# A change to a kernel

A Trainium2 kernel in raw Bass. Each change is traced through the code before it is run; then its result is given, and at the end why.

## The inputs

From the reference program:

~~~python
kernel_name = 'mk_xattn_ffn_d4_seqx_r4_4cb540'
~~~

The reference program's inputs, by name, type and shape:

~~~text
x: float32 [4, 512, 256]
ctx_1024: float32 [4, 512, 256]
mask_Bx1xSxS2_ik1: int32 [4, 1, 512, 512]
L0_xattn_Wq: float32 [256, 256]
L0_xattn_Wk: float32 [256, 256]
L0_xattn_Wv: float32 [256, 256]
L0_ffn_wqkv: float32 [2, 256, 1536]
L0_ffn_q_scale: float32 [2, 64]
L0_ffn_k_scale: float32 [2, 64]
L0_ffn_wo: float32 [2, 512, 256]
L0_ffn_ln_g: float32 [2, 256]
L0_ffn_ln_b: float32 [2, 256]
L0_ffn_w1: float32 [2, 256, 1364]
L0_ffn_b1: float32 [2, 1364]
L0_ffn_w2: float32 [2, 682, 256]
L0_ffn_b2: float32 [2, 256]
L1_xattn_Wq: float32 [256, 256]
L1_xattn_bq: float32 [256]
L1_xattn_Wk: float32 [256, 256]
L1_xattn_bk: float32 [256]
L1_xattn_Wv: float32 [256, 256]
L1_xattn_bv: float32 [256]
L1_xattn_Wo: float32 [256, 256]
L1_ffn_gate_W: float32 [8, 256]
L1_ffn_w1_e: float32 [8, 256, 1024]
L1_ffn_w3_e: float32 [8, 256, 1024]
L1_ffn_w2_e: float32 [8, 1024, 256]
L1_ffn_w1_s: float32 [8, 256, 128]
L1_ffn_w3_s: float32 [8, 256, 128]
L1_ffn_w2_s: float32 [8, 128, 256]
L2_xattn_Wq: float32 [256, 512]
L2_xattn_Wk: float32 [256, 512]
L2_xattn_Wv: float32 [256, 512]
L2_xattn_Wo: float32 [512, 256]
L2_xattn_bo: float32 [256]
L2_ffn_router_w: float32 [8, 256]
L2_ffn_experts_bias: float32 [8]
L2_ffn_w1: float32 [8, 256, 512]
L2_ffn_w3: float32 [8, 256, 512]
L2_ffn_w2: float32 [8, 512, 256]
L2_ffn_sw1: float32 [1, 256, 512]
L2_ffn_sw3: float32 [1, 256, 512]
L2_ffn_sw2: float32 [1, 512, 256]
L3_xattn_Wq: float32 [256, 256]
L3_xattn_bq: float32 [256]
L3_xattn_Wk: float32 [256, 256]
L3_xattn_bk: float32 [256]
L3_xattn_Wv: float32 [256, 256]
L3_xattn_bv: float32 [256]
L3_ffn_Wg: float32 [256, 8]
L3_ffn_W_in: float32 [8, 256, 1024]
L3_ffn_W_out: float32 [8, 512, 256]
~~~

## The kernel

This version passes the check below. Parts that the changes do not touch are left out, as marked.

~~~python
from collections import namedtuple
from contextlib import ExitStack, contextmanager
import numpy as np
# ... lines 4 to 9 stand in the diff
AX = mybir.AxisListType
P = 128
B, N, D = 4, 512, 256
TOK = B * N
NT = N // P
TT = TOK // P
DC = D // P
BANK = 512
EPS = 1e-5
HID = 682
HC = -(-HID // P)
E = 8
TS = 256
ROUTED = (2 * TOK + E * (TS - 1)) // TS
# ... lines 24 to 30 stand in the diff
        sems = [es.enter_context(nc.semaphore(f"{tag}_{n}")) for n in names]
        with nc.Block() as block:
            yield [block] + sems
        for s in sems:
            nc.sync.sem_clear(s)
        nc.all_engine_barrier()
class Names:
    def __init__(self):
# ... lines 39 to 42 left out
def load_stage(nc, names, pairs):
    with stage(nc, names.next("load"), "landed") as (block, landed):
        @block.sync
        def _(sp):
            for dst, src in pairs:
                sp.dma_start(dst, src).then_inc(landed, 16)
            sp.wait_ge(landed, 16 * len(pairs))
# ... lines 50 to 60 left out
def layer_norm(nc, names, ident, X, XN, XNT):
    tag = names.next("ln")
    with ExitStack() as es:
# ... lines 64 to 68 left out
        turned = [es.enter_context(nc.psum_tensor(f"{tag}_turned{c}", [P, N], F32)) for c in range(DC)]
        with stage(nc, tag, "eps_set", "stats_done", "moments_done", "std_done", "rstd_done", "normed", "transposed") as (
                block, eps_set, stats_done, moments_done, std_done, rstd_done, normed, transposed):
            @block.vector
            def _(dve):
                nc.vector.memset(eps[:], EPS).then_inc(eps_set, 1)
                for t in range(NT):
                    nc.vector.bn_stats(stats[:, t, :], X[:, t, :]).then_inc(stats_done, 1)
# ... lines 77 to 83 left out
                for t in range(NT):
                    nc.vector.tensor_scalar(XN[:, t, :], X[:, t, :], mv[:, t, 0:1], rstd[:, t:t + 1],
                                            ALU.subtract, ALU.mult).then_inc(normed, 1)
# ... lines 87 to 97 left out
            if XNT is not None:
                @block.tensor
                def _(pe):
                    for c in range(DC):
                        for t in range(NT):
                            pe.wait_ge(normed, t + 1)
                            last = nc.tensor.transpose(turned[c][:, t * P:(t + 1) * P],
                                                       XN[:, t, c * P:(c + 1) * P], ident[:])
                        last.then_inc(transposed, 1)
Job = namedtuple("Job", "dst terms turns relu scale bias add", defaults=((), (), False, 1.0, None, False))
def products(nc, names, ident, jobs):
    tag = names.next("prod")
    on_dve, nth, count = [], [], [0, 0]
# ... lines 111 to 115 left out
    with ExitStack() as es:
        banks = [es.enter_context(nc.psum_tensor(f"{tag}_bank{i}", [P, BANK], F32)) for i in range(8)]
        with stage(nc, tag, "filled", "emptied_by_act", "emptied_by_dve") as (
                block, filled, emptied_by_act, emptied_by_dve):
            def bank(j):
                rows, cols = jobs[j].dst.shape[0], jobs[j].dst.shape[-1]
                return banks[j % 8][0:rows, 0:cols]
            @block.tensor
            def _(pe):
                for j, job in enumerate(jobs):
                    if j >= 8:
                        pe.wait_ge(emptied_by_dve if on_dve[j - 8] else emptied_by_act, nth[j - 8])
                    for i, (lhsT, rhs) in enumerate(job.terms):
                        last = nc.tensor.matmul(bank(j), lhsT, rhs, start=(i == 0), stop=(i == len(job.terms) - 1))
                    for i, src in enumerate(job.turns):
                        last = nc.tensor.transpose(banks[j % 8][:, i * P:(i + 1) * P], src, ident[:])
                    last.then_inc(filled, 1)
# ... lines 133 to 140 left out
            def _(dve):
                for j, job in enumerate(jobs):
                    if on_dve[j]:
                        dve.wait_ge(filled, j + 1)
                        if job.add:
                            ins = nc.vector.tensor_tensor(job.dst, bank(j), job.dst, ALU.add)
                        elif job.bias is not None:
                            ins = nc.vector.tensor_scalar(job.dst, bank(j), job.bias, job.scale, ALU.add, ALU.mult)
                        elif job.relu:
                            ins = nc.vector.tensor_scalar(job.dst, bank(j), job.scale, 0.0, ALU.mult, ALU.max)
                        elif job.scale != 1.0:
                            ins = nc.vector.tensor_scalar(job.dst, bank(j), job.scale, None, ALU.mult)
                        else:
                            ins = nc.vector.tensor_copy(job.dst, bank(j))
                        ins.then_inc(emptied_by_dve, 1)
Unit = namedtuple("Unit", "terms n lo mask qt head")
Group = namedtuple("Group", "heads outputs parts")
def mask_queries(nc, pool, q_masked, source, head_mask, target, heads, per_group):
    for h in range(heads):
        nc.gpsimd.tensor_scalar(target[:, h, :], source[:, h // per_group, :],
                                head_mask[:, h % per_group:h % per_group + 1], 1.0,
                                ALU.mult, ALU.mult).then_inc(q_masked, 1)
def softmax_attention(nc, names, ident, units, groups, V, outT, row_sum, masking=None):
# ... lines 164 to 181 left out
    with ExitStack() as es:
        def sb(name, shape):
            return es.enter_context(nc.sbuf_tensor(f"{tag}_{name}", shape, F32))
        def ps(name):
            return es.enter_context(nc.psum_tensor(f"{tag}_{name}", [P, BANK], F32))
        S = [ps(f"S{i}") for i in range(3)]
        PT = [ps(f"PT{i}") for i in range(3)]
        O = [ps(f"O{i}") for i in range(2)]
# ... lines 190 to 193 left out
        with stage(nc, tag, "q_masked", "scores_ready", "mask_added", "max_ready", "probs_ready", "turned", "evac_act",
# ... lines 195 to 212 left out
            def _(pe):
                for step in range(steps):
                    i = step
                    if i < U:
# ... lines 217 to 221 left out
                        for k, (lhsT, rhs) in enumerate(u.terms):
                            ins = nc.tensor.matmul(S[i % 3][:, 0:u.n], lhsT, rhs,
                                                   start=(k == 0), stop=(k == len(u.terms) - 1))
                        ins.then_inc(scores_ready, 1)
                    i = step - 2
                    if 0 <= i < U:
# ... lines 228 to 230 left out
                        for k in range(units[i].n // P):
                            ins = nc.tensor.transpose(PT[i % 3][:, k * P:(k + 1) * P],
                                                      probs[:, i % 3, k * P:(k + 1) * P], ident[:])
                        ins.then_inc(turned, 1)
                    for g, k in part_at.get(step, ()):
                        group = groups[g]
                        if k == 0:
# ... lines 238 to 240 left out
                            if g >= 2:
                                pe.wait_ge(out_copied, g - 1)
                        (q0, q1), tiles = group.parts[k]
                        for kt in tiles:
                            for o, row, (v0, v1), h in group.outputs:
                                slot = (g % 2) * slots + group.heads.index(h)
                                ins = nc.tensor.matmul(O[o % 2][row:row + v1 - v0, q0:q1], V[:, kt, v0:v1],
# ... lines 248 to 250 left out
                        if k == len(group.parts) - 1:
                            ins.then_inc(pv_done, 1)
            def copy_out(eng_copy, g):
                outs = sorted({o for o, *_ in groups[g].outputs})
                for o in outs:
                    ins = eng_copy(outT[:, o, :], O[o % 2][:])
                return ins
            @block.scalar
            def _(act):
                for step in range(steps):
                    i = step
                    if i < U:
                        u = units[i]
                        act.wait_ge(max_ready, i + 1)
                        if i >= 3:
                            act.wait_ge(turned, i - 2)
# ... lines 267 to 270 left out
                    if 0 <= i < U and i % 2:
                        act.wait_ge(turned, i + 1)
# ... lines 273 to 310 left out
def scale_heads(nc, names, ident, outT, tiles, row_sum, heads, dv, stride, out, residual):
    tag = names.next("scale")
    with ExitStack() as es:
        T = [es.enter_context(nc.psum_tensor(f"{tag}_T{t}", [P, BANK], F32)) for t in range(NT)]
        inv = es.enter_context(nc.sbuf_tensor(f"{tag}_inv", [P, NT, heads], F32))
        with stage(nc, tag, "turned", "inverted", "scaled") as (block, turned, inverted, scaled):
            @block.tensor
            def _(pe):
                for t in range(NT):
                    for c in range(tiles):
                        ins = nc.tensor.transpose(T[t][:, c * P:(c + 1) * P], outT[:, c, t * P:(t + 1) * P], ident[:])
# ... lines 322 to 335 left out
def silu_attention(nc, names, qm, kT, V, mask, outT, masking, heads=16, per_group=8, slot=32):
# ... lines 337 to 340 left out
    RING, SRING = 12, 5
    with ExitStack() as es:
        S = [es.enter_context(nc.psum_tensor(f"{tag}_S{i}", [P, N], F32)) for i in range(SRING)]
        O = [es.enter_context(nc.psum_tensor(f"{tag}_O{i}", [P, BANK], F32)) for i in range(2)]
        A = es.enter_context(nc.sbuf_tensor(f"{tag}_A", [P, 3, N], F32))
        W = es.enter_context(nc.sbuf_tensor(f"{tag}_W", [P, RING, N], F32))
        with stage(nc, tag, "q_masked", "scores_ready", "silu_done", "masked", "pv_done", "out_copied") as (
# ... lines 348 to 352 left out
            def _(pe):
                for step in range(U + 7):
# ... lines 355 to 364 left out
                    if 0 <= i < U and i % 4 == 3:
# ... lines 366 to 369 left out
                        for j in range(4):
                            h = 4 * g + j
                            ins = nc.tensor.matmul(O[g % 2][j * slot:(j + 1) * slot, :],
# ... lines 373 to 406 left out
def head_major_jobs(dst, xT, weight, groups, relu=False, scale=1.0, bias=None):
# ... lines 408 to 424 left out
def qkv_rope(nc, names, ident, HT, wqkv, table_c, table_s, qT, kT, V):
    tag = names.next("rope")
    H, DH = 8, 64
    R = DH // 2
    HH = 2 * H
    W = HH * DH
    with ExitStack() as es:
        def sb(name, shape):
            return es.enter_context(nc.sbuf_tensor(f"{tag}_{name}", shape, F32))
        QK = [es.enter_context(nc.psum_tensor(f"{tag}_QK{i}", [P, W], F32)) for i in range(3)]
        VB = es.enter_context(nc.psum_tensor(f"{tag}_VB", [P, BANK], F32))
        TR = es.enter_context(nc.psum_tensor(f"{tag}_TR", [P, BANK], F32))
# ... lines 437 to 444 left out
        with stage(nc, tag, "qk_ready", "v_ready", "v_copied", "squared", "summed", "rooted", "clipped", "inverted",
# ... lines 446 to 451 left out
            def _(pe):
                for step in range(NT + 2):
                    t = step
                    if t < NT:
                        if t >= 3:
                            pe.wait_ge(scaled, t - 2)
                        for n in range(3):
# ... lines 459 to 461 left out
                            for c in range(DC):
                                ins = nc.tensor.matmul(bank, HT[:, c, t * P:(t + 1) * P],
# ... lines 464 to 468 left out
                    if t >= 0:
                        pe.wait_ge(roped, t + 1)
                        for z in range(2):
                            if 2 * t + z:
                                pe.wait_ge(turned_copied, 2 * t + z)
                            for c in range(4):
                                ins = nc.tensor.transpose(TR[:, c * P:(c + 1) * P],
# ... lines 476 to 498 left out
            def _(dve):
# ... lines 500 to 509 left out
                for t in range(NT):
# ... lines 511 to 525 left out
                    for lo in (0, R):
                        for z in range(2):
                            nc.vector.tensor_tensor(heads(rot[:, t % 2, :])[:, z, :, lo:lo + R],
                                                    heads(unit[:, t % 2, :])[:, z, :, R - lo:DH - lo],
                                                    table_s[:, t, z, lo:lo + R].unsqueeze(1).to_broadcast([P, H, R]),
                                                    ALU.mult).then_inc(rot_done, 1)
# ... lines 532 to 535 left out
            def _(pool):
                for t in range(NT):
                    pool.wait_ge(scaled, t + 1)
                    if t >= 2:
                        pool.wait_ge(turned, 2 * (t - 1))
                    for z in range(2):
                        tab = table_c[:, t, z, :].unsqueeze(1).to_broadcast([P, H, DH])
                        nc.gpsimd.tensor_tensor(heads(out[:, t % 2, :])[:, z], heads(unit[:, t % 2, :])[:, z], tab,
                                                ALU.mult).then_inc(straight, 1)
def norm_shifted(nc, names, mean_mat, HT, HN, gain, shift):
    tag = names.next("nsh")
    with ExitStack() as es:
        MU = es.enter_context(nc.psum_tensor(f"{tag}_mu", [P, N], F32))
        VAR = es.enter_context(nc.psum_tensor(f"{tag}_var", [P, N], F32))
        dev = es.enter_context(nc.sbuf_tensor(f"{tag}_dev", [P, DC, N], F32))
        sq = es.enter_context(nc.sbuf_tensor(f"{tag}_sq", [P, DC, N], F32))
        std = es.enter_context(nc.sbuf_tensor(f"{tag}_std", [P, N], F32))
        eps = es.enter_context(nc.sbuf_tensor(f"{tag}_eps", [P, 1], F32))
        with stage(nc, tag, "mean_ready", "dev_ready", "squared", "var_ready", "std_ready", "inverted", "scaled",
# ... lines 555 to 557 left out
            def _(pe):
                for c in range(DC):
                    ins = nc.tensor.matmul(MU[:], mean_mat[:], HT[:, c, 0:N], start=(c == 0), stop=(c == DC - 1))
                ins.then_inc(mean_ready, 1)
                for c in range(DC):
                    pe.wait_ge(squared, c + 1)
                    ins = nc.tensor.matmul(VAR[:], mean_mat[:], sq[:, c, :], start=(c == 0), stop=(c == DC - 1))
                ins.then_inc(var_ready, 1)
            @block.vector
            def _(dve):
                nc.vector.memset(eps[:], EPS).then_inc(eps_set, 1)
                dve.wait_ge(mean_ready, 1)
                for c in range(DC):
                    nc.vector.tensor_tensor(dev[:, c, :], HT[:, c, 0:N], MU[:], ALU.subtract).then_inc(dev_ready, 1)
# ... lines 572 to 575 left out
                for c in range(DC):
                    nc.vector.tensor_tensor(sq[:, c, :], dev[:, c, :], std[:], ALU.mult).then_inc(scaled, 1)
# ... lines 578 to 589 left out
def gated_mlp(nc, names, HN, w1, b1a, b1g, w2, ones_row, b2_row, hidden, Y):
    tag = names.next("mlp")
    with ExitStack() as es:
        G = [es.enter_context(nc.psum_tensor(f"{tag}_G{i}", [P, N], F32)) for i in range(3)]
        A = [es.enter_context(nc.psum_tensor(f"{tag}_A{i}", [P, N], F32)) for i in range(3)]
        O = [es.enter_context(nc.psum_tensor(f"{tag}_O{i}", [P, BANK], F32)) for i in range(2)]
        gate = es.enter_context(nc.sbuf_tensor(f"{tag}_gate", [P, 2, N], F32))
        with stage(nc, tag, "pair_ready", "gate_ready", "hidden_ready", "out_ready", "added") as (
                block, pair_ready, gate_ready, hidden_ready, out_ready, added):
            rows = [min(P, HID - f * P) for f in range(HC)]
            @block.tensor
            def _(pe):
                for f, m in enumerate(rows):
                    if f >= 3:
                        pe.wait_ge(hidden_ready, f - 2)
                    for bank, lo in ((G[f % 3], HID + f * P), (A[f % 3], f * P)):
                        for c in range(DC):
                            ins = nc.tensor.matmul(bank[0:m, :], w1[:, c, lo:lo + m], HN[:, c, :],
                                                   start=(c == 0), stop=(c == DC - 1))
                    ins.then_inc(pair_ready, 1)
                for t in range(NT):
                    if t == 0:
                        pe.wait_ge(hidden_ready, HC)
# ... lines 613 to 618 left out
                    nc.tensor.matmul(o, ones_row, b2_row, start=False, stop=True).then_inc(out_ready, 1)
            @block.scalar
            def _(act):
                for f, m in enumerate(rows):
                    act.wait_ge(pair_ready, f + 1)
                    if f >= 2:
                        act.wait_ge(hidden_ready, f - 1)
                    nc.scalar.activation(gate[0:m, f % 2, :], G[f % 3][0:m, :], ACT.Gelu,
                                         bias=b1g[0:m, f:f + 1]).then_inc(gate_ready, 1)
            @block.vector
            def _(dve):
                for f, m in enumerate(rows):
                    dve.wait_ge(gate_ready, f + 1)
                    nc.vector.scalar_tensor_tensor(hidden[0:m, f, :], A[f % 3][0:m, :], b1a[0:m, f:f + 1],
                                                   gate[0:m, f % 2, :], ALU.add, ALU.mult).then_inc(hidden_ready, 1)
                for t in range(NT):
                    dve.wait_ge(out_ready, t + 1)
                    nc.vector.tensor_tensor(Y[:, t, :], Y[:, t, :], O[t % 2][:, 0:D], ALU.add).then_inc(added, 1)
def route(nc, names, C, moe, logits, bias_bc, slot, gate, tile_expert, XN_all, xs, zeroed, first):
    tag = names.next("route")
    TE = TT * E
    with ExitStack() as es:
        def sb(name, shape):
            return es.enter_context(nc.sbuf_tensor(f"{tag}_{name}", shape, F32))
# ... lines 643 to 665 left out
        with stage(nc, tag, "stored", "chain", "shifted", "expo_done", "selected", "counted") as (
# ... lines 667 to 669 left out
            def _(sp):
                if first:
                    sp.wait_ge(zeroed, 16)
                if moe.shared:
                    sp.dma_start(xs[0:TOK, :].rearrange("(t p) d -> p t d", p=P), XN_all[:]).then_inc(stored, 16)
                    sp.wait_ge(stored, 16)
# ... lines 676 to 685 left out
            def _(dve):
                done = [0]
                def link(ins):
                    done[0] += 1
                    ins.then_inc(chain, 1)
# ... lines 691 to 701 left out
                v.sem_inc(shifted, 1)
# ... lines 703 to 714 left out
                v.sem_inc(selected, 1)
# ... lines 716 to 753 left out
                link(v.tensor_tensor(tcmp[:], count.unsqueeze(2).to_broadcast([P, E, E]),
                                     C["tile_steps"].unsqueeze(1).to_broadcast([P, E, E]), ALU.is_gt))
                link(v.tensor_reduce(tiles[:], tcmp[:], AX.X, ALU.add))
                link(v.tensor_tensor(tcmp[:], tiles[:].unsqueeze(1).to_broadcast([P, E, E]), C["before"], ALU.mult))
                link(v.tensor_reduce(start_t[:], tcmp[:], AX.X, ALU.add))
                link(v.tensor_tensor(end_t[:], start_t[:], tiles[:], ALU.add))
                link(v.tensor_scalar(start_t[:], start_t[:], float(TS), None, ALU.mult))
                for c in range(2):
                    link(v.tensor_tensor(work[:, c], sel[:, c], start_t[:].unsqueeze(1).to_broadcast([P, TT, E]),
                                         ALU.mult))
                link(v.tensor_reduce(place[:], work[:], AX.X, ALU.add))
                link(v.tensor_tensor(place[:], place[:], loc[:], ALU.add))
                link(v.tensor_scalar(slot, place[:], float(SHARED * TS), None, ALU.add))
                link(v.memset(te[:], float(E)))
                link(v.tensor_tensor(tecmp[:], end_t[:].unsqueeze(1).to_broadcast([P, ROUTED, E]),
                                     C["tile_ids"].unsqueeze(2).to_broadcast([P, ROUTED, E]), ALU.is_le))
                link(v.tensor_reduce(te[:, SHARED:], tecmp[:], AX.X, ALU.add))
                link(v.tensor_scalar(te[:, SHARED:], te[:, SHARED:], float(E - 1), None, ALU.min))
                link(v.tensor_copy(tile_expert, te[:]))
# ... lines 773 to 778 stand in the diff
    assert TILES == 2 * PAIRS + 1
# ... lines 780 to 921 stand in the diff
                tile(PAIRS, 0, True)
def combine(nc, names, moe, X_all, os_, slot, gate, dst, gathered, before):
    tag = names.next("comb")
    G = len(gathered)
    with ExitStack() as es:
        S = es.enter_context(nc.sbuf_tensor(f"{tag}_S", [P, TT, D], F32))
        R = es.enter_context(nc.sbuf_tensor(f"{tag}_R", [P, G, 2, D], F32))
        with stage(nc, tag, "landed", "added", "row_done", "stored") as (block, landed, added, row_done, stored):
            @block.sync
            def _(sp):
                if moe.shared:
                    sp.dma_start(S[:], os_[0:TOK, :].rearrange("(t p) d -> p t d", p=P)).then_inc(landed, 16)
                if dst is not None:
                    for k in range(NT):
                        sp.wait_ge(row_done, NT * (k + 1))
                        sp.dma_start(dst[k * N:(k + 1) * N, :].rearrange("(t p) d -> p t d", p=P),
                                     X_all[:, NT * k:NT * (k + 1), :]).then_inc(stored, 16)
                    sp.wait_ge(stored, 16 * NT)
# ... lines 940 to 949 left out
            def _(dve):
                done = 0
                if moe.shared:
                    dve.wait_ge(landed, 16)
                for t in range(TT):
# ... lines 955 to 958 left out
                    for k, (row, g) in enumerate(terms):
                        ins = nc.vector.scalar_tensor_tensor(X_all[:, t, :], row, g, X_all[:, t, :],
                                                             ALU.mult, ALU.add)
                        if k < len(terms) - 1:
                            done += 1
                            ins.then_inc(added, 1)
                            dve.wait_ge(added, done)
                    ins.then_inc(row_done, 1)
def program(nc, A, out, stop):
    names = Names()
    xs = nc.dram_tensor("xs", [(ROUTED + SHARED) * TS, D], F32, kind="Internal").ap()
    os_ = nc.dram_tensor("os", [(ROUTED + SHARED) * TS, D], F32, kind="Internal").ap()
    with ExitStack() as outer:
        def sbo(name, shape, dt=F32):
            return outer.enter_context(nc.sbuf_tensor(name, shape, dt))
# ... lines 974 to 976 left out
        tile_expert = sbo("tile_expert", [P, SHARED + ROUTED], I32)
# ... lines 978 to 988 left out
        ident = C["ident"]
# ... lines 990 to 993 left out
        with stage(nc, "zero", "set") as (block, zeros_set):
# ... lines 995 to 998 left out
            def _(sp):
                sp.wait_ge(zeros_set, 1)
                each = ROUTED * TS // P
                sp.dma_start(xs[TOK:, :].rearrange("(p t) d -> p t d", p=P),
                             zeros[:].unsqueeze(1).to_broadcast([P, each, D])).then_inc(zeroed, 16)
# ... lines 1004 to 1011 left out
        def batch_phase(weights, work, body):
            with ExitStack() as es:
                W = {n: es.enter_context(nc.sbuf_tensor(names.next("w_" + n), list(A[n].shape), F32)) for n in weights}
# ... lines 1015 to 1023 left out
        def l0_cross(b, W, T):
            fetch(b, T)
            layer_norm(nc, names, ident, T["X"], T["XN"], T["XNT"])
            V = T["V"]
# ... lines 1028 to 1048 left out
        with ExitStack() as es:
            W = {n: es.enter_context(nc.sbuf_tensor("w0_" + n, list(A["f_" + n].shape[1:]), F32)) for n in ffn_weights}
# ... lines 1051 to 1056 left out
            with nc.Fori(0, 2) as depth:
                pairs = []
                for n in ffn_weights:
                    dst, src = W[n][:], A["f_" + n]
                    if len(dst.shape) == 3:
                        dst = dst.rearrange("p a b -> p (a b)")
# ... lines 1063 to 1075 left out
                with nc.Fori(0, B) as b:
                    Y, HT, V = T["Y"], T["HT"], T["V"]
# ... lines 1078 to 1114 left out
        def experts(moe, bias_bc, dst):
            n = len(moes_done)
            route(nc, names, C, moe, logits, bias_bc, slot[:], gate[:], tile_expert[:], Y_all, xs, zeroed, n == 0)
            expert_tiles(nc, names, ident, moe, xs, os_, tile_expert, Y_all, slot, scattered, n * 2 * TT * 16)
            combine(nc, names, moe, X_all, os_, slot, gate, dst, gathered, n * 2 * TT // len(gathered) * 16)
            moes_done.append(moe)
        base = {"X": tok, "XN": tok, "XNT": wid, "ctxT": wid, "LG": ([P, NT, E], F32)}
        def l1_cross(b, W, T):
            with stage(nc, names.next("mask"), "unused") as (block, _unused):
                @block.sync
                def _(sp):
                    sp.dma_start(T["mask_int"][:].rearrange("p k q -> p (k q)"),
                                 A["maskT"][bass.ds(b, 1)].rearrange("o p f -> (o p) f")).then_inc(mask_landed, 16)
                @block.vector
                def _(dve):
                    nc.vector.tensor_tensor(T["X"][:], element(X_all, b), element(Y_all, b), ALU.add)
# ... lines 1131 to 1135 left out
            V = T["V"]
# ... lines 1137 to 1141 left out
            with stage(nc, names.next("mask"), "unused") as (block, _unused):
# ... lines 1143 to 1148 left out
            silu_attention(nc, names, T["qm"], T["kT"], V, T["mask"], T["ONT"],
                           (T["qT"], C["head_mask"], T["qm"], 16, 8))
            products(nc, names, ident, out_projection_jobs(T["ONT"], 4, W["L1_xattn_Wo"], T["X"], None, None))
            router_tail(b, T, W["L1_ffn_gate_W"])
        batch_phase(["L1_xattn_Wq", "L1_xattn_bq", "L1_xattn_Wk", "L1_xattn_bk", "L1_xattn_Wv", "L1_xattn_bv",
                     "L1_xattn_Wo", "L1_ffn_gate_W"],
                    dict(base, qT=wid, kT=wid, V=quad, ONT=quad, qm=([P, 16, N], F32), mask_int=([P, NT, N], I32), mask=quad),
# ... lines 1156 to 1162 stand in the diff
        def l2_cross(b, W, T):
            fetch(b, T)
            layer_norm(nc, names, ident, T["X"], T["XN"], T["XNT"])
            V = T["V"]
            products(nc, names, ident,
                     head_major_jobs(T["qT"], T["XNT"], W["L2_xattn_Wq"], 4, scale=0.125)
                     + head_major_jobs(T["kT"], T["ctxT"], W["L2_xattn_Wk"], 4)
# ... lines 1170 to 1179 left out
            products(nc, names, ident, out_projection_jobs(T["ONT"], 4, W["L2_xattn_Wo"], T["X"], ones_row,
                                                           W["L2_xattn_bo"][0:1, :]))
            router_tail(b, T, W["L2_ffn_router_w"])
        batch_phase(["L2_xattn_Wq", "L2_xattn_Wk", "L2_xattn_Wv", "L2_xattn_Wo", "L2_xattn_bo", "L2_ffn_router_w"],
                    dict(base, qT=quad, kT=quad, V=quad, ON=quad, ONT=quad, qm=([P, 8, N], F32),
                         row_sum=([P, NT, 8], F32)), l2_cross)
        if stop == 4:
            return finish()
# ... lines 1188 to 1194 stand in the diff
        def l3_cross(b, W, T):
            fetch(b, T)
            layer_norm(nc, names, ident, T["X"], T["XN"], T["XNT"])
            V = T["V"]
            products(nc, names, ident,
                     head_major_jobs(T["qT"], T["XNT"], W["L3_xattn_Wq"], DC, scale=0.0625, bias=W["L3_xattn_bq"])
                     + head_major_jobs(T["kT"], T["ctxT"], W["L3_xattn_Wk"], DC, bias=W["L3_xattn_bk"])
                     + token_major_jobs(lambda t: V[:, t, 0:D], T["ctxT"], W["L3_xattn_Wv"], 0, D,
                                        ones_row=ones_row, bias_row=W["L3_xattn_bv"][0:1, :]))
            units = [Unit([(T["qT"][:, c, qt * P:(qt + 1) * P], T["kT"][:, c, :]) for c in range(DC)], N, 0, None,
                          qt, 0) for qt in range(NT)]
            groups = [full_group([0], [(c, 0, (c * P, (c + 1) * P), 0) for c in range(DC)])]
            softmax_attention(nc, names, ident, units, groups, V, T["ONT"], T["row_sum"])
            scale_heads(nc, names, ident, T["ONT"], DC, T["row_sum"], 1, D, D, T["XN"], T["X"])
            router_tail(b, T, W["L3_ffn_Wg"])
        batch_phase(["L3_xattn_Wq", "L3_xattn_bq", "L3_xattn_Wk", "L3_xattn_bk", "L3_xattn_Wv", "L3_xattn_bv",
                     "L3_ffn_Wg"],
# ... lines 1212 to 1218 stand in the diff
    p = np.arange(P)
    pos = (np.arange(NT)[None, :] * P + p[:, None]).astype(np.float32)
    half = np.arange(0, 64, 2, dtype=np.float32)
    inv_freq = (np.float32(1.0) / np.float32(10000.0) ** (half / np.float32(64))).astype(np.float32)
    freqs = (pos[..., None] * inv_freq).astype(np.float32).astype(np.float64)
    freqs = np.concatenate([freqs, freqs], -1)
    base = (half.astype(np.float64) + 0.4 * 64) / (1.4 * 64)
    scale = base[None, None, :] ** ((pos[..., None].astype(np.float64) - N // 2) / 64.0)
    scale = np.concatenate([scale, scale], -1)
    sign = np.where(np.arange(64) < 32, -1.0, 1.0)
    rope_c = np.stack([np.cos(freqs) * scale * 8.0, np.cos(freqs) / scale], 2)
    rope_s = np.stack([np.sin(freqs) * scale * 8.0 * sign, np.sin(freqs) / scale * sign], 2)
# ... lines 1231 to 1233 left out
    tabs = {
        "ident": np.eye(P), "ones": np.ones((P, P)), "upper": (p[:, None] < p[None, :]),
        "mean": np.full((P, P), 1.0 / D), "mask": np.concatenate([prev, own], 1),
# ... lines 1237 to 1243 left out
    return np.concatenate([np.asarray(tabs[n], np.float32).reshape(P, k) for n, k in CONSTS], 1)
def rows(w):
# ... lines 1246 to 1255 left out
def layout(i):
    i = {k: np.asarray(v) for k, v in i.items()}
    A = {"consts": constants(), "x": i["x"].reshape(TOK, D)}
# ... lines 1259 to 1277 left out
        A[n] = i[n].reshape(1, D)
    A["L1_ffn_gate_W"] = rows(i["L1_ffn_gate_W"].T)
    A["L2_ffn_router_w"] = rows(i["L2_ffn_router_w"].T)
    A["L3_ffn_Wg"] = rows(i["L3_ffn_Wg"])
    A["L2_ffn_experts_bias"] = i["L2_ffn_experts_bias"].reshape(1, E)
    f = {n: i["L0_ffn_" + n] for n in ("wqkv", "q_scale", "k_scale", "wo", "ln_g", "ln_b", "w1", "b1", "w2", "b2")}
    def padded(v, n):
        out = np.zeros((n,) + v.shape[1:], v.dtype)
        out[:v.shape[0]] = v
        return out
    A["f_wqkv"] = np.stack([rows(w) for w in f["wqkv"]])
    A["f_wo"] = np.stack([rows(w) for w in f["wo"]])
    A["f_w1"] = np.stack([rows(w) for w in f["w1"]])
    A["f_w2"] = np.stack([rows(padded(w, HC * P)) for w in f["w2"]])
    A["f_b1a"] = np.stack([column(padded(v[:HID], HC * P)) for v in f["b1"]])
    A["f_b1g"] = np.stack([column(padded(v[HID:], HC * P)) for v in f["b1"]])
    A["f_b2"] = f["b2"].reshape(2, 1, D)
    A["f_ln_g"] = np.stack([column(v) for v in f["ln_g"]])
    A["f_ln_b"] = np.stack([column(v) for v in f["ln_b"]])
    qk = np.stack([f["q_scale"], f["k_scale"]], 1)
    swapped = np.concatenate([qk[..., 32:], qk[..., :32]], -1)
# ... lines 1299 to 1318 stand in the diff
def kernel(**inputs):
    import concourse.bacc as _bacc
    from concourse.bass_utils import run_bass_kernel_spmd as _run
    nc = _bacc.Bacc("TRN2", target_bir_lowering=False, num_devices=1)
    arrays, aps = {}, {}
    for name, a in layout(inputs).items():
        arrays["in_" + name] = a
        aps[name] = nc.dram_tensor("in_" + name, a.shape, mybir.dt.from_np(a.dtype), kind="ExternalInput").ap()
    out = nc.dram_tensor("out_x", (TOK, D), F32, kind="ExternalOutput").ap()
    program(nc, aps, out, STOP)
    r = _run(nc, [arrays], core_ids=[0])
    return r.results[0]["out_x"].reshape(B, N, D)
~~~

## The check

Each version is built for the chip and then run in the instruction-level simulator with its race detector on. The run must end, and the outputs must be finite and agree with the reference within bounds. A version can fail by a data race, a semaphore race, a deadlock, NaN or inf, wrong values, a read of memory that it has not written, or a refusal by the build. The simulator fills memory that was never written with NaN and refuses most reads of bytes that still belong to an earlier tile.

## Change 1, to the kernel above

~~~diff
--- before.py
+++ after.py
@@ -4,6 +4,7 @@
 import concourse.bass as bass
 from concourse import mybir
 F32 = mybir.dt.float32
+F32R = mybir.dt.float32r
 I32 = mybir.dt.int32
 ALU = mybir.AluOpType
 ACT = mybir.ActivationFunctionType
@@ -24,7 +25,7 @@
 SHARED = TOK // TS
 CAPACITY = 640
 NEG = -1.0e30
-Moe = namedtuple("Moe", "gates hidden func shared w13 w2 own_scale shared_scale")
+Moe = namedtuple("Moe", "gates hidden func shared weights own_scale shared_scale")
 @contextmanager
 def stage(nc, tag, *names):
     with ExitStack() as es:
@@ -773,6 +774,8 @@
 def expert_tiles(nc, names, ident, moe, xs, os_, tile_expert, XN_all, slot, scattered, before):
     tag = names.next("exp")
     NF = moe.hidden // P
+    W13 = 2 * DC * P
+    QUARTERS, PER = 4, NF // 4
     BASE = 0 if moe.shared else SHARED
     TILES = ROUTED + SHARED - BASE
     PAIRS = TILES // 2
@@ -780,142 +783,214 @@
     HALF = TS // P
     RING, ORING = 4, 2
     assert NF % RING == 0
+    SCATTERS = TT // SHARED
     with ExitStack() as es:
-        def sb(name, shape):
-            return es.enter_context(nc.sbuf_tensor(f"{tag}_{name}", shape, F32))
+        def sb(name, shape, dtype=F32):
+            return es.enter_context(nc.sbuf_tensor(f"{tag}_{name}", shape, dtype))
         def ps(name):
             return es.enter_context(nc.psum_tensor(f"{tag}_{name}", [P, BANK], F32))
-        w13 = [sb(f"w13_{u}", [P, 2, DC, moe.hidden]) for u in range(2)]
-        w2 = [sb(f"w2_{u}", [P, NF, D]) for u in range(2)]
-        X = [sb(f"X{u}", [P, HALF, D]) for u in range(2)]
-        XT = [sb(f"XT{u}", [P, DC, TS]) for u in range(2)]
-        hidden = [sb(f"hidden{u}", [P, NF, TS]) for u in range(2)]
+        raw = sb("raw", [P, NF, W13 + D])
+        w_high = [sb(f"w_high{u}", [P, NF, W13 + D], F32R) for u in range(2)]
+        w_low = [sb(f"w_low{u}", [P, NF, W13 + D], F32R) for u in range(2)]
+        X = sb("X", [P, HALF, D])
+        x_high = sb("x_high", [P, DC, TS], F32R)
+        x_low = sb("x_low", [P, DC, TS], F32R)
+        h_high = sb("h_high", [P, NF, TS], F32R)
+        h_low = sb("h_low", [P, NF, TS], F32R)
         gated = sb("gated", [P, 2, TS])
-        Y = [sb(f"Y{u}", [P, HALF, D]) for u in range(2)]
+        hidden = sb("hidden", [P, 2, TS])
+        Y = sb("Y", [P, HALF, D])
         turned = ps("turned")
         H = [ps(f"H{i}") for i in range(RING)]
         O = [ps(f"O{i}") for i in range(ORING)]
-        names_ = ["weights0", "weights1", "rows0", "rows1", "rows_turned", "turned_copied", "pair_ready", "gate_ready",
-                  "hidden_ready", "out_ready", "out_copied", "stored0", "stored1"]
-        with stage(nc, tag, *names_) as (block, weights0, weights1, rows0, rows1, rows_turned, turned_copied,
-                                         pair_ready, gate_ready, hidden_ready, out_ready, out_copied,
-                                         stored0, stored1):
-            weights, rows, stored = (weights0, weights1), (rows0, rows1), (stored0, stored1)
+        names_ = ["raw0", "raw1", "raw2", "raw3", "rows_landed", "stored",
+                  "weights_rounded", "w13_split", "w2_split", "rows_turned", "rows_rounded", "rows_split", "pair_ready", "gate_ready",
+                  "hidden_ready", "hidden_split", "out_ready", "out_copied"]
+        with stage(nc, tag, *names_) as (block, raw0, raw1, raw2, raw3, rows_landed, stored,
+                                         weights_rounded, w13_split, w2_split, rows_turned, rows_rounded, rows_split,
+                                         pair_ready, gate_ready, hidden_ready, hidden_split, out_ready, out_copied):
+            landed = (raw0, raw1, raw2, raw3)
             @block.sync
             def _(sp):
-                def load(i, u):
-                    e = sp.value_load(tile_expert[0:1, bass.ds(BASE + i, 1)], min_val=0,
-                                      max_val=E if moe.shared else E - 1)
-                    sp.dma_start(X[u][:], xs[bass.ds((BASE + i) * TS, TS), :].rearrange("(s p) d -> p s d", p=P))\
-                        .then_inc(rows[u], 16)
-                    sp.dma_start(w13[u][:].rearrange("p a c f -> p (a c f)"),
-                                 moe.w13[bass.ds(e, 1)].rearrange("o p f -> (o p) f")).then_inc(weights[u], 16)
-                    sp.dma_start(w2[u][:].rearrange("p k d -> p (k d)"),
-                                 moe.w2[bass.ds(e, 1)].rearrange("o p f -> (o p) f")).then_inc(weights[u], 16)
-                def store(i, u):
+                def expert(i):
+                    return sp.value_load(tile_expert[0:1, bass.ds(BASE + i, 1)], min_val=0,
+                                         max_val=E if moe.shared else E - 1)
+                def load_rows(i):
+                    sp.dma_start(X[:], xs[bass.ds((BASE + i) * TS, TS), :].rearrange("(s p) d -> p s d", p=P))\
+                        .then_inc(rows_landed, 16)
+                def load_quarter(e, q):
+                    n = PER * (W13 + D)
+                    sp.dma_start(raw[:, q * PER:(q + 1) * PER, :].rearrange("p f n -> p (f n)"),
+                                 moe.weights[bass.ds(e, 1), :, q * n:(q + 1) * n].rearrange("o p f -> (o p) f"))\
+                        .then_inc(landed[q], 16)
+                def load_weights(i):
+                    e = expert(i)
+                    for q in range(QUARTERS):
+                        sp.wait_ge(w13_split, (i - 1) * NF + (q + 1) * PER)
+                        sp.wait_ge(w2_split, (i - 1) * NF + (q + 1) * PER)
+                        load_quarter(e, q)
+                def store(i):
                     sp.wait_ge(out_copied, ORING + HALF * (i + 1))
-                    sp.dma_start(os_[bass.ds((BASE + i) * TS, TS), :].rearrange("(s p) d -> p s d", p=P), Y[u][:])\
-                        .then_inc(stored[u], 16)
+                    sp.dma_start(os_[bass.ds((BASE + i) * TS, TS), :].rearrange("(s p) d -> p s d", p=P), Y[:])\
+                        .then_inc(stored, 16)
                 def turns(lo, hi):
                     with sp.Fori(lo, hi) as pair:
                         for u in range(2):
-                            store(2 * pair + u, u)
-                            load(2 * pair + u + 2, u)
-                for u in range(2):
-                    sp.sem_inc(stored[u], 16)
+                            i = 2 * pair + u
+                            sp.wait_ge(rows_turned, i + 2)
+                            load_rows(i + 2)
+                            load_weights(i + 2)
+                            store(i)
+                sp.sem_inc(stored, 16)
                 if not moe.shared:
                     sp.wait_ge(scattered, before + 2 * TT * 16)
-                for u in range(2):
-                    load(u, u)
+                load_rows(0)
+                e = expert(0)
+                for q in range(QUARTERS):
+                    load_quarter(e, q)
+                sp.wait_ge(rows_turned, 1)
+                load_rows(1)
+                load_weights(1)
                 if moe.shared:
                     turns(0, SHARED // 2 - 1)
                     sp.wait_ge(scattered, before + 2 * TT * 16)
                     turns(SHARED // 2 - 1, PAIRS - 1)
                 else:
                     turns(0, PAIRS - 1)
-                store(TILES - 3, 0)
-                load(TILES - 1, 0)
-                store(TILES - 2, 1)
-                store(TILES - 1, 0)
-                sp.wait_ge(stored[0], 16 * (PAIRS + 2))
-                sp.wait_ge(stored[1], 16 * (PAIRS + 1))
+                sp.wait_ge(rows_turned, TILES - 1)
+                load_rows(TILES - 1)
+                load_weights(TILES - 1)
+                for i in range(TILES - 3, TILES):
+                    store(i)
+                sp.wait_ge(stored, 16 * (TILES + 1))
             @block.gpsimd
             def _(pool):
-                for t in range(TT):
+                def scatter(t):
                     for c in range(2):
                         pool.indirect_dma_start(xs, bass.IndirectOffsetOnAxis(ap=slot[:, c, t:t + 1], axis=0),
                                                 XN_all[:, t, :], None).then_inc(scattered, 16)
+                def split_w2(i, u, f):
+                    pool.wait_ge(weights_rounded, i * NF + f + 1)
+                    nc.gpsimd.tensor_tensor(w_low[u][:, f, W13:], raw[:, f, W13:], w_high[u][:, f, W13:],
+                                            ALU.subtract).then_inc(w2_split, 1)
+                def tile(i, u, last=False):
+                    for f in range(NF):
+                        if not last:
+                            split_w2(i + 1, 1 - u, f)
+                        pool.wait_ge(hidden_ready, RING + i * NF + f + 1)
+                        nc.gpsimd.tensor_tensor(h_low[:, f, :], hidden[:, f % 2, :], h_high[:, f, :], ALU.subtract)\
+                            .then_inc(hidden_split, 1)
+                if not moe.shared:
+                    for t in range(TT):
+                        scatter(t)
+                for f in range(NF):
+                    split_w2(0, 0, f)
+                if moe.shared:
+                    for i in range(SHARED - 2):
+                        for t in range(i * TT // (SHARED - 2), (i + 1) * TT // (SHARED - 2)):
+                            scatter(t)
+                        tile(i, i % 2)
+                with pool.Fori((SHARED - 2) // 2 if moe.shared else 0, PAIRS) as pair:
+                    for u in range(2):
+                        tile(2 * pair + u, u)
+                tile(2 * PAIRS, 0, True)
                 pool.wait_ge(scattered, before + 2 * TT * 16)
             @block.tensor
             def _(pe):
-                def turn_rows(i, u, nth):
-                    pe.wait_ge(rows[u], 16 * nth)
+                def turn_rows(i):
+                    pe.wait_ge(rows_landed, 16 * (i + 1))
                     for c in range(DC):
                         for s in range(HALF):
                             ins = nc.tensor.transpose(turned[:, c * TS + s * P:c * TS + (s + 1) * P],
-                                                      X[u][:, s, c * P:(c + 1) * P], ident[:])
+                                                      X[:, s, c * P:(c + 1) * P], ident[:])
                     ins.then_inc(rows_turned, 1)
                 def tile(pair, u, last):
                     i = 2 * pair + u
-                    pe.wait_ge(turned_copied, i + 1)
-                    pe.wait_ge(weights[u], 32 * (pair + 1))
+                    pe.wait_ge(rows_split, i + 1)
                     for f in range(NF):
+                        pe.wait_ge(w13_split, i * NF + f + 1)
                         pe.wait_ge(hidden_ready, i * NF + f + 1)
                         for a in range(2):
                             for c in range(DC):
-                                ins = nc.tensor.matmul(H[f % RING][:, a * TS:(a + 1) * TS],
-                                                       w13[u][:, a, c, f * P:(f + 1) * P], XT[u][:, c, :],
-                                                       start=(c == 0), stop=(c == DC - 1))
+                                cols = slice((a * DC + c) * P, (a * DC + c + 1) * P)
+                                for k, (w, x) in enumerate(((w_high, x_high), (w_high, x_low), (w_low, x_high))):
+                                    ins = nc.tensor.matmul(H[f % RING][:, a * TS:(a + 1) * TS], w[u][:, f, cols],
+                                                           x[:, c, :], start=(c == 0 and k == 0),
+                                                           stop=(c == DC - 1 and k == 2))
                         ins.then_inc(pair_ready, 1)
                     if not last:
-                        turn_rows(i + 1, 1 - u, pair + 1 + u)
+                        turn_rows(i + 1)
                     for s in range(HALF):
-                        if s == 0:
-                            pe.wait_ge(hidden_ready, (i + 1) * NF + RING)
                         pe.wait_ge(out_copied, HALF * i + s + 1)
                         for f in range(NF):
-                            ins = nc.tensor.matmul(O[s][:, 0:D], hidden[u][:, f, s * P:(s + 1) * P], w2[u][:, f, :],
-                                                   start=(f == 0), stop=(f == NF - 1))
+                            if s == 0:
+                                pe.wait_ge(w2_split, i * NF + f + 1)
+                                pe.wait_ge(hidden_split, 2 + i * NF + f + 1)
+                            for k, (h, w) in enumerate(((h_high, w_high), (h_high, w_low), (h_low, w_high))):
+                                ins = nc.tensor.matmul(O[s][:, 0:D], h[:, f, s * P:(s + 1) * P], w[u][:, f, W13:],
+                                                       start=(f == 0 and k == 0), stop=(f == NF - 1 and k == 2))
                         ins.then_inc(out_ready, 1)
-                turn_rows(0, 0, 1)
+                turn_rows(0)
                 with pe.Fori(0, PAIRS) as pair:
                     for u in range(2):
                         tile(pair, u, False)
                 tile(PAIRS, 0, True)
             @block.scalar
             def _(act):
-                def tile(pair, u):
+                def round_weights(u, f, nth):
+                    if f % PER == 0:
+                        act.wait_ge(landed[f // PER], 16 * nth)
+                    nc.scalar.activation(w_high[u][:, f, :], raw[:, f, :], ACT.Copy).then_inc(weights_rounded, 1)
+                def tile(pair, u, last=False):
                     i = 2 * pair + u
                     for f in range(NF):
                         act.wait_ge(pair_ready, i * NF + f + 1)
                         act.wait_ge(hidden_ready, i * NF + f + RING - 1)
                         nc.scalar.activation(gated[:, f % 2, :], H[f % RING][:, 0:TS], moe.func)\
                             .then_inc(gate_ready, 1)
+                        if not last:
+                            round_weights(1 - u, f, i + 2)
                     for s in range(HALF):
                         act.wait_ge(out_ready, HALF * i + s + 1)
-                        act.wait_ge(stored[u], 16 * (pair + 1))
-                        nc.scalar.activation(Y[u][:, s, :], O[s][:, 0:D], ACT.Copy).then_inc(out_copied, 1)
+                        act.wait_ge(stored, 16 * (i + 1))
+                        nc.scalar.activation(Y[:, s, :], O[s][:, 0:D], ACT.Copy).then_inc(out_copied, 1)
                 act.sem_inc(out_copied, ORING)
+                for f in range(NF):
+                    round_weights(0, f, 1)
                 with act.Fori(0, PAIRS) as pair:
                     for u in range(2):
                         tile(pair, u)
-                tile(PAIRS, 0)
+                tile(PAIRS, 0, True)
             @block.vector
             def _(dve):
-                def copy_turned(i, u):
+                def split_rows(i):
                     dve.wait_ge(rows_turned, i + 1)
-                    nc.vector.tensor_copy(XT[u][:], turned[:].rearrange("p (c n) -> p c n", c=DC))\
-                        .then_inc(turned_copied, 1)
+                    both = turned[:].rearrange("p (c n) -> p c n", c=DC)
+                    nc.vector.tensor_copy(x_high[:], both).then_inc(rows_rounded, 1)
+                    dve.wait_ge(rows_rounded, i + 1)
+                    nc.vector.tensor_tensor(x_low[:], both, x_high[:], ALU.subtract).then_inc(rows_split, 1)
+                def split_w13(i, u, f):
+                    dve.wait_ge(weights_rounded, i * NF + f + 1)
+                    nc.vector.tensor_tensor(w_low[u][:, f, 0:W13], raw[:, f, 0:W13], w_high[u][:, f, 0:W13],
+                                            ALU.subtract).then_inc(w13_split, 1)
                 def tile(pair, u, last):
                     i = 2 * pair + u
                     for f in range(NF):
                         dve.wait_ge(gate_ready, i * NF + f + 1)
-                        nc.vector.tensor_tensor(hidden[u][:, f, :], gated[:, f % 2, :], H[f % RING][:, TS:2 * TS],
-                                                ALU.mult).then_inc(hidden_ready, 1)
+                        dve.wait_ge(hidden_split, i * NF + f + 1)
+                        for dst in (h_high[:, f, :], hidden[:, f % 2, :]):
+                            ins = nc.vector.tensor_tensor(dst, gated[:, f % 2, :], H[f % RING][:, TS:2 * TS],
+                                                          ALU.mult)
+                        ins.then_inc(hidden_ready, 1)
+                        if not last:
+                            split_w13(i + 1, 1 - u, f)
                     if not last:
-                        copy_turned(i + 1, 1 - u)
+                        split_rows(i + 1)
                 dve.sem_inc(hidden_ready, RING)
-                copy_turned(0, 0)
+                dve.sem_inc(hidden_split, 2)
+                split_rows(0)
+                for f in range(NF):
+                    split_w13(0, 0, f)
                 with dve.Fori(0, PAIRS) as pair:
                     for u in range(2):
                         tile(pair, u, False)
@@ -1156,7 +1231,7 @@
                     l1_cross)
         if stop == 2:
             return finish()
-        experts(Moe("softmax", 1024, ACT.Silu, True, A["L1_w13"], A["L1_w2"], 0.5, 0.5 / 8), None,
+        experts(Moe("softmax", 1024, ACT.Silu, True, A["L1_weights"], 0.5, 0.5 / 8), None,
                 out if stop == 3 else None)
         if stop == 3:
             return
@@ -1188,7 +1263,7 @@
         with ExitStack() as es:
             ebias = es.enter_context(nc.sbuf_tensor("expert_bias", [P, E], F32))
             load_stage(nc, names, [(ebias[:], A["L2_ffn_experts_bias"].to_broadcast([P, E]))])
-            experts(Moe("top2", 512, ACT.Silu, True, A["L2_w13"], A["L2_w2"], 1.0, 1.0), ebias[:],
+            experts(Moe("top2", 512, ACT.Silu, True, A["L2_weights"], 1.0, 1.0), ebias[:],
                     out if stop == 5 else None)
         if stop == 5:
             return
@@ -1212,7 +1287,7 @@
                     dict(base, qT=quad, kT=quad, V=quad, ONT=quad, row_sum=([P, NT, 1], F32)), l3_cross)
         if stop == 6:
             return finish()
-        experts(Moe("capacity", 512, ACT.Gelu, False, A["L3_w13"], A["L3_w2"], 1.0, 0.0), None, out)
+        experts(Moe("capacity", 512, ACT.Gelu, False, A["L3_weights"], 1.0, 0.0), None, out)
 CONSTS = [("ident", P), ("ones", P), ("upper", P), ("mean", P), ("mask", 2 * P), ("rope_c", NT * 2 * 64),
           ("rope_s", NT * 2 * 64), ("countdown", E), ("tile_steps", E), ("before", E * E), ("tile_ids", ROUTED), ("head_mask", 8), ("pair_mask", 2)]
 def constants():
@@ -1299,20 +1374,20 @@
     A["f_qk"] = np.ascontiguousarray(np.broadcast_to(qk.reshape(2, 1, 128), (2, P, 128)))
     A["f_qk_sw"] = np.ascontiguousarray(np.broadcast_to(swapped.reshape(2, 1, 128), (2, P, 128)))
     def expert_weights(w1, w3, w2):
-        w13 = np.stack([w1, w3], 1).reshape(w1.shape[0], 2, DC, P, -1).transpose(0, 3, 1, 2, 4)
-        w2 = w2.reshape(w2.shape[0], -1, P, D).transpose(0, 2, 1, 3)
-        return (np.ascontiguousarray(w13).reshape(w13.shape[0], P, -1),
-                np.ascontiguousarray(w2).reshape(w2.shape[0], P, -1))
+        n = w1.shape[0]
+        w13 = np.stack([w1, w3], 1).reshape(n, 2, DC, P, -1, P).transpose(0, 3, 4, 1, 2, 5)
+        w2 = w2.reshape(n, -1, P, D).transpose(0, 2, 1, 3)
+        return np.ascontiguousarray(np.concatenate([w13.reshape(n, P, -1, 2 * DC * P), w2], -1)).reshape(n, P, -1)
     def beside(w):
         return w.transpose(1, 0, 2).reshape(1, D, -1)
-    A["L1_w13"], A["L1_w2"] = expert_weights(
+    A["L1_weights"] = expert_weights(
         np.concatenate([i["L1_ffn_w1_e"], beside(i["L1_ffn_w1_s"])]),
         np.concatenate([i["L1_ffn_w3_e"], beside(i["L1_ffn_w3_s"])]),
         np.concatenate([i["L1_ffn_w2_e"], i["L1_ffn_w2_s"].reshape(1, -1, D)]))
-    A["L2_w13"], A["L2_w2"] = expert_weights(
+    A["L2_weights"] = expert_weights(
         np.concatenate([i["L2_ffn_w1"], i["L2_ffn_sw1"]]), np.concatenate([i["L2_ffn_w3"], i["L2_ffn_sw3"]]),
         np.concatenate([i["L2_ffn_w2"], i["L2_ffn_sw2"]]))
-    A["L3_w13"], A["L3_w2"] = expert_weights(i["L3_ffn_W_in"][:, :, :512], i["L3_ffn_W_in"][:, :, 512:],
+    A["L3_weights"] = expert_weights(i["L3_ffn_W_in"][:, :, :512], i["L3_ffn_W_in"][:, :, 512:],
                                              i["L3_ffn_W_out"])
     return A
 STOP = None
~~~

### Trace

1. The diff, in order:
   - `F32R` is added. `Moe` merges `w13`, `w2` into `weights`.
   - `expert_tiles` sizes: `W13` = 512. `PER` = 2 for hidden 1024 and 1 for 512. `SCATTERS` is unused.
   - Buffers: one `raw`, double `w_high`/`w_low`, and single `X`, `x_high`, `x_low`, `h_high`, `h_low`, `Y`; `gated` and `hidden` have two slots. PSUM is `turned`, four `H`, two `O`: 7 banks.
   - Semaphores: 18 names.
   - sync: quarter loads, and loads now come before `store(i)`.
   - gpsimd: scatters spread over tiles, `split_w2`, `h_low`.
   - tensor: three products per term. scalar: `round_weights`. vector: `split_rows`, `split_w13`, two products per `f`.
   - Three `experts` calls and the `layout` packing.

2. Sizes. `ROUTED` = 6136//256 = 23 and `SHARED` = 8. Shared: TILES 31, PAIRS 15. L3: TILES 23, PAIRS 11. Both satisfy `TILES == 2 * PAIRS + 1`.

3. Space at NF = 8, per partition: `raw` is 8·768·4 = 24576, and the four weight buffers are 98304. `X`, `x_high`, `x_low`, `gated`, `hidden`, `Y` are 2048 each, 12288. `h_high`+`h_low` are 16384. The sum is 151552. `X_all` and `Y_all` are apparently 16384 each, and the constants 1905·4 = 7620, giving 188.3 KiB against about 208 usable. Some outer allocations are left out; the named ones (`slot`, `gate`, `logits`, `tile_expert`) are small by use.

4. Packing. `w13` reshapes to (n,2,DC,P,NF,P) and transposes to (n,P,NF,2,DC,P), so the column is (a·DC+c)·128+j, equal to `cols`. `w2` becomes (n,P,NF,D) and follows at column 512, matching `W13:`. Quarter `q*n:(q+1)*n` with n = PER·768 covers exactly blocks `q*PER:(q+1)*PER`. The `Moe` calls have seven positional values for seven fields. Expert index 8 is within the nine stacked experts of L1.

5. Operands. Every pair matmul takes F32R on both sides, and so does every down matmul; each such tile is written by an instruction whose output is F32R. Transposes keep F32 `X` and `ident`. GpSimd's subtracts touch only SBUF (`raw`, `w_high`, `w_low`, `hidden`, `h_high`, `h_low`). `x_low` reads one PSUM input and one SBUF input. The Trainium skill does not say how GpSimd rounds to fp32r; a remaining uncertainty.

6. Can `raw` be overwritten early? `load_weights(1)`, q=0, NF=8 waits both splits ≥ 2: blocks 0 and 1 of tile 0 subtracted. Each split waits `weights_rounded, i * NF + f + 1`, so scalar has read them too. For tile 16: 15·8+2 = 122 on both. The last, tile 30, q=3: 29·8+8 = 240, the count after tiles 0..29. `landed` for tile i+1 is awaited at 16·(i+2), matching its (i+2)th load. Only one load per quarter semaphore is in flight.

7. `w_high[1-u]` is rewritten in tile i after `act.wait_ge(pair_ready, i * NF + f + 1)`. That matmul follows the down matmuls of tile i-1 on the tensor queue; the Trainium skill's TensorE page says matmuls start and complete in program order. `w_low` is written after `weights_rounded`, so it inherits that order. Scalar's prologue fills buffer 0 and tile 0 fills buffer 1.

8. Is single `h_high` overwritten while tile i-1's down product reads it? Vector waits `gate_ready` of tile i, behind `pair_ready` of tile i, behind tile i-1's down products. `h_low` waits `hidden_ready`, later still. The two-slot `hidden` uses `hidden_split, i * NF + f + 1` with an initial 2: at n=2 it needs 3, hence item 0 subtracted. At n=9 it needs 10, eight real ones, items 0..7. Slot 9%2 last held item 7. Correct.

9. Only the second of the two vector products increments `hidden_ready`. Does it cover `h_high`? The skill's PSUM page gives VectorE as a strict FIFO queue, and the instruction behind it uses the same inputs at the same size, so the later write finishes last. No vector instruction there reads `h_high`. The queue order closes it, though this rests on FIFO completion more than a separate increment would.

10. Rings. `H`: n=4 needs `hidden_ready` ≥ 5, one real increment above 4: item 0 consumed by both products. `gated`: n=2 needs 5, one real, item 0. `O[s]` at tile 1, s=0 needs 3, one real copy beyond `ORING`. Scalar's gate read of bank H ends before vector's reads through `gate_ready`, so no bank is shared at one time.

11. Rows. `load_rows(i+2)` waits `rows_turned` ≥ i+2: tile i+1 is turned, `X` free. `x_high` for i+1 is written after `rows_turned` ≥ i+2, whose transposes follow all pair matmuls of tile i. `rows_rounded, i + 1` orders the same-engine read of `x_high`. `turned` is not rewritten until the tensor engine passes `rows_split` for that tile.

12. Output. `Y` at tile i waits `stored` ≥ 16·(i+1), an initial 16 plus i stores. `store(i)` waits 2+2(i+1), both halves. The final wait is 16·32 for 31 stores plus the initial increment. Final loads: the loop ends with i=27 loading tile 29, then tile 30 loads after `rows_turned` ≥ 30, then stores 28, 29, 30. All tiles appear once.

13. Deadlock from loads ahead of the store? Scalar in tile i needs raw tile i+1, issued in iteration i-1 ahead of `store(i-1)`; it waits splits of tile i, done in tile i-1. Scalar's output copy in tile i needs `store(i-1)`, which follows those loads and the copies of tile i-1. Pool's `split_w2(i+1, f)` needs scalar's rounding f, which needs gate f and items up to f-2 hidden. Vector at f needs pool only through f-2. No cycle.

14. Startup: sync loads rows 0 and four quarters; scalar rounds 8; vector and pool each split 8; sync then proceeds with tile 1. In L3 pool scatters first, and sync waits on that alone. No circular wait.

15. Scatters, shared: ranges i·16//6 for i = 0..5 cover t = 0..15. Pool runs tiles 0..5 statically, then pairs 3..14, then 30. Sync's first part loads up to tile 7, all shared rows, then waits the whole scatter count before tile 8. Pool's last scatters need only tile 4's work, so that wait ends.

16. `hidden_split` gets increments from vector's `sem_inc` and from pool. Pool's first one waits `hidden_ready` ≥ 5, set by vector after its `sem_inc`, so the two are ordered. `stored` likewise has one store in flight at a time.

17. Accuracy. high·high + high·low + low·high drops only low·low. `start` is at c=0,k=0 and `stop` at the last. The a=1 group's start clears bits, not the finished a=0 data, as the PSUM page states. Small rounding changes could in principle move a later expert choice, but this is near fp32 quality.

18. Weighing. No failing step was found. The riskiest new access is the single-buffered `h_high` rewritten each tile, closed by `act.wait_ge(pair_ready, i * NF + f + 1)` behind in-order matmuls. Residual doubt lies with fp32r handling on GpSimd, unseen allocations and register-valued waits. The expected outcome is a pass.

Verdict before the run: it passes the check (chance of passing: 80 in 100).

### Result

The version passed the check.

## Why change 1 passed

A near version failed with a data race:

~~~text
RaceCondition: Single-core race (core 0)
READ(exp67_x_high) without proper synchronization with prior op WRITE(exp67_x_high) which is DVE instruction #2246, but this READ is only synchronized with DVE instructions through #2245.
Prior Instruction I-6449 : DVE TensorCopy wait:S[exp67_rows_turned]>=1 out=[dt.float32r@exp67_x_high_set:[[512, 128], [1, 512]]] in=[dt.float32@exp67_turned_set:[[512, 128], [1, 512]]] 
Current Instruction I-6450 : DVE TensorTensor out=[dt.float32r@exp67_x_low_set:[[512, 128], [1, 512]]] in=[dt.float32@exp67_turned_set:[[512, 128], [1, 512]], dt.float32r@exp67_x_high_set:[[512, 128], [1, 512]]] op=AluOpType.subtract  update:S[exp67_rows_split]++1
~~~

From that version to this one:

~~~diff
--- before.py
+++ after.py
@@ -805,9 +805,9 @@
         O = [ps(f"O{i}") for i in range(ORING)]
         names_ = ["raw0", "raw1", "raw2", "raw3", "rows_landed", "stored",
-                  "weights_rounded", "w13_split", "w2_split", "rows_turned", "rows_split", "pair_ready", "gate_ready",
+                  "weights_rounded", "w13_split", "w2_split", "rows_turned", "rows_rounded", "rows_split", "pair_ready", "gate_ready",
                   "hidden_ready", "hidden_split", "out_ready", "out_copied"]
         with stage(nc, tag, *names_) as (block, raw0, raw1, raw2, raw3, rows_landed, stored,
-                                         weights_rounded, w13_split, w2_split, rows_turned, rows_split, pair_ready,
-                                         gate_ready, hidden_ready, hidden_split, out_ready, out_copied):
+                                         weights_rounded, w13_split, w2_split, rows_turned, rows_rounded, rows_split,
+                                         pair_ready, gate_ready, hidden_ready, hidden_split, out_ready, out_copied):
             landed = (raw0, raw1, raw2, raw3)
             @block.sync
@@ -967,5 +967,6 @@
                     dve.wait_ge(rows_turned, i + 1)
                     both = turned[:].rearrange("p (c n) -> p c n", c=DC)
-                    nc.vector.tensor_copy(x_high[:], both)
+                    nc.vector.tensor_copy(x_high[:], both).then_inc(rows_rounded, 1)
+                    dve.wait_ge(rows_rounded, i + 1)
                     nc.vector.tensor_tensor(x_low[:], both, x_high[:], ALU.subtract).then_inc(rows_split, 1)
                 def split_w13(i, u, f):
@@ -978,7 +979,8 @@
                         dve.wait_ge(gate_ready, i * NF + f + 1)
                         dve.wait_ge(hidden_split, i * NF + f + 1)
-                        nc.vector.tensor_tensor(hidden[:, f % 2, :], gated[:, f % 2, :], H[f % RING][:, TS:2 * TS],
-                                                ALU.mult)
-                        nc.vector.tensor_copy(h_high[:, f, :], hidden[:, f % 2, :]).then_inc(hidden_ready, 1)
+                        for dst in (h_high[:, f, :], hidden[:, f % 2, :]):
+                            ins = nc.vector.tensor_tensor(dst, gated[:, f % 2, :], H[f % RING][:, TS:2 * TS],
+                                                          ALU.mult)
+                        ins.then_inc(hidden_ready, 1)
                         if not last:
                             split_w13(i + 1, 1 - u, f)
~~~

The easiest place to break is `split_rows`, where one vector instruction writes `x_high` and the next reads all of it. The near version had `nc.vector.tensor_copy(x_high[:], both)` with no increment. Its run stopped at I-6450, the subtract, which read `x_high` synchronized only through DVE #2245, while the copy I-6449 was #2246.

This version adds `.then_inc(rows_rounded, 1)` and `dve.wait_ge(rows_rounded, i + 1)`. With one increment per tile, the count is met only by that tile's copy. The rule comes from the message, and the VectorE page agrees: the DRAIN does not make a same-engine read-after-write safe. Queue order starts the subtract second, but does not make the copy's data visible.

The near version had the same shape in `tile`: `hidden` was written, then read by `nc.vector.tensor_copy(h_high[:, f, :], hidden[:, f % 2, :])` without a wait. Its run stopped earlier, so that pair was not run. Here both destinations are computed from `gated` and `H`, so no vector instruction reads the other's output. The single `ins.then_inc(hidden_ready, 1)` sits on the later product; VectorE is a strict FIFO, and the detector accepted this form.

The trace in hindsight. The forecast was right. Step 11 decided it: "`rows_rounded, i + 1` orders the same-engine read of `x_high`". Step 9 covered the two products, though step 18 named `h_high` reuse as the riskiest access instead. Step 3 is false at "giving 188.3 KiB": 151552 + 32768 + 7620 is 191940 bytes, 187.4 KiB; it still fits. Step 3 also rested on left-out allocations. The result settles build space, step 9's shared increment for the detector, operand acceptance and accuracy within the bounds. How GpSimd handles fp32r on a chip stays open.

To carry over. When a change splits a value into a rounded part and a remainder on one vector queue, check that each instruction reading the previous one's output stands behind a wait that covers that write or an explicit drain, or computes from older inputs instead.
